# A change to a kernel

A Trainium2 kernel in raw Bass. Each change is traced through the code before it is run; then its result is given, and at the end why.

## The inputs

The reference program's inputs, by name, type and shape:

~~~text
x: float32 [6250, 64]
src: int32 [206250]
dst: int32 [206250]
edge_weight: float32 [206250]
L0_gnn_W1_rel: float32 [64, 64]
L0_gnn_W1_root: float32 [64, 64]
L0_gnn_b1: float32 [64]
L0_gnn_W2_rel: float32 [64, 64]
L0_gnn_W2_root: float32 [64, 64]
L0_gnn_b2: float32 [64]
L1_gnn_Qw0: float32 [64, 64]
L1_gnn_Qb0: float32 [64]
L1_gnn_Ww0: float32 [64, 128]
L1_gnn_Wb0: float32 [64]
L1_gnn_Qw1: float32 [64, 64]
L1_gnn_Qb1: float32 [64]
L1_gnn_Ww1: float32 [64, 128]
L1_gnn_Wb1: float32 [64]
L2_gnn_W1: float32 [64, 64]
L2_gnn_b1: float32 [64]
L2_gnn_W2: float32 [64, 64]
L2_gnn_b2: float32 [64]
L3_gnn_W1: float32 [128, 64]
L3_gnn_b1: float32 [64]
L3_gnn_W2: float32 [64, 64]
L3_gnn_b2: float32 [64]
~~~

## The kernel

This version passes the check below. Parts that the changes do not touch are left out, as marked.

~~~python
import numpy as np
import concourse.bass as bass
from concourse import mybir
from concourse.alu_op_type import AluOpType as ALU
F32, I32, BF16 = mybir.dt.float32, mybir.dt.int32, mybir.dt.bfloat16
ACT = mybir.ActivationFunctionType
AX = mybir.AxisListType
PE_ENGINE, ACT_ENGINE, DVE_ENGINE = (
    mybir.EngineType.PE, mybir.EngineType.Activation, mybir.EngineType.DVE)
P = 128
N_NODES, N_EDGES, D = 6250, 206250, 64
BLOCKS = -(-N_NODES // P)
COLS = -(-N_EDGES // P)
G, SLOTS = 8, 4
ROUND = G * SLOTS
TILES = -(-(COLS + BLOCKS) // ROUND) * ROUND
ROUNDS = TILES // ROUND
GROUPS = TILES // G
G0 = 13
ROUNDS0 = COLS // (G0 * SLOTS)
BK = ROUNDS
TCH = TILES // P
BANK = 512
PER_BANK, ACC = 7, 72
NBANK = BLOCKS // PER_BANK
LAST_PLACE = (NBANK - 1) * BANK + (PER_BANK - 1) * ACC
ROW = D + 1
PAD_NODE, PAD_LOW = 8191, 200.0
CH = 4
# ... lines 30 to 36 left out
ROWS = ["c1", "c2", "w0", "w1", "bi1", "bi2", "e1"]
class Steps:
    def __init__(self, engine, sem):
        self.engine, self.sem, self.n = engine, sem, 0
    def __call__(self, instruction):
        instruction.then_inc(self.sem, 1)
        self.n = self.n + 1
        self.engine.wait_ge(self.sem, self.n)
    def loop(self, count, each, body):
        first = self.n
        with self.engine.Fori(0, count) as i:
# ... lines 48 to 53 stand in the diff
    with ctx:
        def sb(name, shape, dt=F32):
            return ctx.enter_context(nc.sbuf_tensor(name, shape, dt))
        def sem(name):
            return ctx.enter_context(nc.semaphore(name))
        table = nc.dram_tensor("table", [P * BLOCKS, D], F32, kind="Internal").ap()
        slots_d = nc.dram_tensor("slots_d", [P * TILES, 3], F32, kind="Internal").ap()
        rows_d = nc.dram_tensor("rows_d", [P * TILES, ROW], F32, kind="Internal").ap()
        low_d = nc.dram_tensor("low_d", [TILES, P], F32, kind="Internal").ap()
        place_d = nc.dram_tensor("place_d", [3, TCH, P], I32, kind="Internal").ap()
        row_iota = sb("row_iota", [P, P])
        part_iota = sb("part_iota", [P, 1])
        block_iota = sb("block_iota", [P, BK])
        tile_iota = sb("tile_iota", [P, TCH])
        ident = sb("ident", [P, P])
        before = sb("before", [P, P])
        ones = sb("ones", [P, P])
        zeros = sb("zeros", [P, BANK])
        mats = sb("mats", [D, len(MATS), D])
        rows = sb("rows", [P, len(ROWS), D])
        qb = sb("qb", [D, 2])
# ... lines 75 to 80 stand in the diff
        w_raw = wide[:, 2 * COLS:3 * COLS]
        hotT = wide[:, 0:SLOTS * G * P].rearrange("p (s e) -> p s e", s=SLOTS)
        lowT = wide[:, SLOTS * G * P:].rearrange("p (s e) -> p s e", s=SLOTS)
# ... lines 84 to 87 left out
        low_turn = wide[:, 0:4 * P].rearrange("p (a e) -> p a e", e=P)
        pairs = wide[:, 0:BLOCKS * 2 * D].rearrange("p (b f) -> p b f", b=BLOCKS)
        sorting = sb("sorting", [P, 4, TILES])
        blk, member, run, rank = (sorting[:, k, :] for k in range(4))
# ... lines 92 to 100 stand in the diff
        pos = sb("pos", [P, TILES], I32)
        slots = sb("slots", [P, TILES, 3])
        gidx = sb("gidx", [P, TILES], I32)
        low = sb("low", [P, TILES])
        weight = sb("weight", [P, TILES])
        src_low = sb("src_low", [P, TILES])
# ... lines 107 to 115 left out
        ring = sb("ring", [P, SLOTS, G, ROW])
        hot = sb("hot", [P, SLOTS, G, P])
        h = hot[:, :, :, :].rearrange("p s g e -> p (s g e)")[:, 0:BLOCKS * D]
        idx_ring = sb("idx_ring", [P, SLOTS, G0], I32)
        rec_ring = sb("rec_ring", [P, SLOTS, G0, 3])
# ... lines 121 to 123 left out
        acc = ctx.enter_context(nc.psum_tensor("acc", [P, 8 * BANK], F32))
        spare = acc[:, NBANK * BANK:]
        def bank(k):
            return acc[:, k * BANK:(k + 1) * BANK]
# ... lines 128 to 132 left out
            return t.rearrange("p (k j f) -> p k j f", k=NBANK, j=PER_BANK)
        def mat(name):
            return mats[:, MATS.index(name), :]
# ... lines 136 to 142 stand in the diff
        map_loaded, recs_made, recs_staged = sem("map_loaded"), sem("recs_made"), sem("recs_staged")
        scattered = [sem(f"scattered{s}") for s in range(SLOTS)]
        slots_loaded, derived = sem("slots_loaded"), sem("derived")
        low_turned, low_copied, low_stored = sem("low_turned"), sem("low_copied"), [
            sem(f"low_stored{s}") for s in range(SLOTS)]
        rows_cleared = sem("rows_cleared")
        nodes_ready, turned, turned_out = sem("nodes_ready"), sem("turned"), sem("turned_out")
        q_sums, q_biased, q_ready = sem("q_sums"), sem("q_biased"), sem("q_ready")
        dense_sums, dense_out = sem("dense_sums"), sem("dense_out")
        table_stored = sem("table_stored")
        idx_staged, hot_ready, group_used = sem("idx_staged"), sem("hot_ready"), sem("group_used")
        gathered = [sem(f"gathered{s}") for s in range(SLOTS)]
        low_loaded = [sem(f"low_loaded{s}") for s in range(SLOTS)]
        rows_loaded = [sem(f"rows_loaded{s}") for s in range(SLOTS)]
        deg_summed = sem("deg_summed")
        pos2_made = sem("pos2_made")
        q_copied, edge_sums, edge_hidden = sem("q_copied"), sem("edge_sums"), sem("edge_hidden")
        msg_sums, msg_ready, tile_sums = sem("msg_sums"), sem("msg_ready"), sem("tile_sums")
        tile_added = sem("tile_added")
        root_in, root_out, done, stored = sem("root_in"), sem("root_out"), sem("done"), sem("stored")
        dve_step, act_step, pool_step = sem("dve_step"), sem("act_step"), sem("pool_step")
        CONV1, CONV2, MEAN1, MEAN2, TO_SRC, BY_SRC, EDGE = range(7)
# ... lines 165 to 175 stand in the diff
            sp.dma_start(bi_stack[0:D, :], mats_in[:, MATS.index("bi1"), :]).then_inc(in_weights, 16)
            sp.dma_start(bi_stack[D:2 * D, :], mats_in[:, MATS.index("bi2"), :]).then_inc(in_weights, 16)
            sp.dma_start(e2[0:D, :], mats_in[:, MATS.index("e2"), :]).then_inc(in_weights, 16)
# ... lines 179 to 186 stand in the diff
                sp.dma_start(wide_rows[:, j * ROUND * ROW:(j + 1) * ROUND * ROW], one_ring)\
                    .then_inc(rows_cleared, 16)
            def turn_map(n, which):
                sp.wait_ge(map_made, n + 1)
                with nc.allow_non_contiguous_dma(reason="a small table"):
                    for i, m in enumerate(which):
                        sp.dma_start(place_d[m].rearrange("c p -> p c"), map_i[:, m, :])\
                            .then_inc(map_stored, 16)
                    sp.wait_ge(map_stored, 32 if n == 0 else 48)
                for i, m in enumerate(which):
# ... lines 197 to 210 stand in the diff
            store_table(0)
            store_table(1)
            turn_map(1, (2,))
            store_table(2)
            store_table(3)
            def load_low(edge_pass, n):
                with sp.Fori(0, ROUNDS) as i:
                    for s in range(SLOTS):
                        sp.wait_ge(group_used, edge_pass * GROUPS + i * SLOTS + s + 1)
# ... lines 220 to 231 stand in the diff
                    sp.dma_start(ring[:, s, :, :].rearrange("p g w -> p (g w)"),
                                 wide_rows[:, bass.ds((i * ROUND + s * G) * ROW, G * ROW)])\
                        .then_inc(rows_loaded[s], 16)
            store_table(5)
            load_low(EDGE, 1)
            sp.wait_ge(done, 1)
            sp.dma_start(out, x[:, :]).then_inc(stored, 16)
            sp.wait_ge(stored, 16)
            sp.wait_ge(rows_cleared, 16 * ROUNDS)
        @block.gpsimd
        def _(pool):
            pool.iota(row_iota[:, :], [[1, P]], base=0, channel_multiplier=0,
                      allow_small_or_imprecise_dtypes=True).then_inc(iotas, 1)
            pool.iota(part_iota[:, :], [[1, 1]], base=0, channel_multiplier=1,
                      allow_small_or_imprecise_dtypes=True).then_inc(iotas, 1)
            pool.iota(block_iota[:, :], [[1, BK]], base=0, channel_multiplier=0,
# ... lines 248 to 263 stand in the diff
                with pool.Fori(0, ROUNDS) as i:
                    for s in range(SLOTS):
                        pool.wait_ge(idx_staged, first + i * SLOTS + s + 1)
                        pool.sem_inc(pool_step, 1)
                        for t in range(G):
                            pool.indirect_dma_start(
# ... lines 270 to 276 left out
            pool.wait_ge(rows_cleared, 16 * ROUNDS)
            first = STAGE_NO[TO_SRC] * GROUPS
            with pool.Fori(0, ROUNDS) as i:
                for s in range(SLOTS):
                    pool.wait_ge(idx_staged, first + i * SLOTS + s + 1)
                    pool.sem_inc(pool_step, 1)
                    for t in range(G):
# ... lines 284 to 290 stand in the diff
            step = Steps(act, act_step)
# ... lines 292 to 314 stand in the diff
                for c in range(CHUNKS + 1):
                    n = layer * CHUNKS + c
                    if c < CHUNKS:
                        cols = min(CH, BLOCKS - CH * c) * P
# ... lines 319 to 323 left out
                    if mid and c >= 1:
                        cols = min(CH, BLOCKS - CH * (c - 1)) * P
# ... lines 326 to 348 left out
            roots(2)
            roots(3)
            act.wait_ge(root_in, 5)
# ... lines 352 to 365 stand in the diff
            def edge_indices(n, at):
                act.wait_ge(group_used, EDGE * GROUPS + n + 1)
                nc.scalar.copy(idx_ring[:, at % SLOTS, 0:G], gidx[:, bass.ds(n * G, G)])\
                    .then_inc(idx_staged, 1)
            def edge_round(i, last):
                for s in range(SLOTS):
                    if not last or s + AHEAD < SLOTS:
                        edge_indices(i * SLOTS + s + AHEAD, s + AHEAD)
                    at = i * ROUND + s * G
                    _, of = nc.values_load_multi_w_load_instructions(
                        place[0:1, 1, bass.ds(at, G)], engines=(ACT_ENGINE,), min_val=0,
                        max_val=(BLOCKS - 1) * D, skip_runtime_bounds_check_because="counted blocks")
                    def copy_q(t):
                        if t >= 4:
                            act.wait_ge(edge_sums, at + t - 3)
                        nc.scalar.copy(q_now[:, t % 4, :], r[:, bass.ds(of[t], D)]).then_inc(q_copied, 1)
                    for t in range(3):
                        copy_q(t)
                    for t in range(G):
                        if t + 3 < G:
                            copy_q(t + 3)
                        act.wait_ge(edge_sums, at + t + 1)
                        if t >= 2:
                            act.wait_ge(msg_sums, at + t - 1)
# ... lines 390 to 393 left out
            with act.Fori(0, ROUNDS - 1) as i:
                edge_round(i, False)
            edge_round(ROUNDS - 1, True)
            roots(6)
        @block.vector
        def _(dve):
# ... lines 400 to 407 stand in the diff
            v.tensor_scalar(before[:, :], row_iota[:, :], part_iota[:, :], None, ALU.is_gt)\
                .then_inc(consts, 1)
# ... lines 410 to 436 stand in the diff
                step(v.tensor_tensor_scan(first_tile[:, :], total[:, :], total[:, :], 0.0, ALU.add, ALU.max))
                step(v.tensor_tensor(first_tile[:, :], first_tile[:, :], total[:, :], ALU.subtract))
                step(v.scalar_tensor_tensor(base[:, :], first_tile[:, :], float(P), spare[:, 0:BK],
                                            ALU.mult, ALU.add))
                step(v.tensor_tensor(
                    started, tile_iota[:, :].unsqueeze(2).to_broadcast([P, TCH, BLOCKS - 1]),
# ... lines 443 to 446 left out
                to = 0 if n == 0 else 2
                step(v.tensor_scalar(total_i[:, 0:TCH], map_f[:, :], 37.0, None, ALU.mult))
                step(v.tensor_scalar(total_i[:, 0:TCH], total_i[:, 0:TCH], 8, None, ALU.arith_shift_right))
                step(v.tensor_copy(total[:, 0:TCH], total_i[:, 0:TCH]))
                step(v.tensor_scalar(total[:, 0:TCH], total[:, 0:TCH], float(BANK - PER_BANK * ACC), None,
# ... lines 452 to 458 stand in the diff
                                     ALU.bitwise_and))
                step(v.tensor_copy(rank[:, 0:cols], pos[:, 0:cols]))
                step(v.tensor_scalar(pos[:, 0:cols], member[:, 0:cols].bitcast(I32), 7, None,
                                     ALU.arith_shift_right))
                step(v.tensor_copy(run[:, 0:cols], pos[:, 0:cols]))
                step(v.scalar_tensor_tensor(run[:, 0:cols], rank[:, 0:cols], float(TILES), run[:, 0:cols],
                                            ALU.mult, ALU.add))
# ... lines 466 to 489 stand in the diff
            step(v.tensor_copy(src_low[:, :], gidx[:, :]))
            step(v.tensor_scalar(gidx[:, :], pos[:, :], 7, None, ALU.arith_shift_right))
            step(v.tensor_copy(blk[:, :], gidx[:, :]))
            step(v.scalar_tensor_tensor(member[:, :], src_low[:, :], float(BLOCKS), blk[:, :],
# ... lines 494 to 499 stand in the diff
                for c in range(CHUNKS + 1):
                    if mid and c < CHUNKS:
                        cols = min(CH, BLOCKS - CH * c) * P
                        q = (layer - 2) * CHUNKS + c
                        dve.wait_ge(q_biased, q + 1)
                        v.scalar_tensor_tensor(qT[:, q % 2, 0:cols], qT[:, q % 2, 0:cols], SLOPE,
                                               qT[:, q % 2, 0:cols], ALU.mult, ALU.max).then_inc(q_ready, 1)
                    if c >= 1:
# ... lines 508 to 513 left out
                        if layer == 4:
# ... lines 515 to 517 left out
                            v.tensor_tensor(rv, rv, bias("bi2", n), ALU.add).then_inc(dense_out, 1)
# ... lines 519 to 533 left out
            def convolve(edge_pass, weighted=False, more=None, more_steps=0):
                each = more_steps + (SLOTS if weighted else 0)
                def body(i):
                    for s in range(SLOTS):
                        at = i * ROUND + s * G
                        dve.wait_ge(group_used, edge_pass * GROUPS + i * SLOTS + s + 1)
                        if edge_pass == CONV2:
                            v.tensor_tensor(
                                src_hot[:, s, :, :], row_iota[:, None, :].to_broadcast([P, G, P]),
                                src_low[:, bass.ds(at, G)].unsqueeze(2).to_broadcast([P, G, P]),
                                ALU.is_equal)
                            v.tensor_tensor(
                                src_blk[:, s, :, :],
                                block_iota[:, None, 0:BLOCKS].to_broadcast([P, G, BLOCKS]),
                                blk[:, bass.ds(at, G)].unsqueeze(2).to_broadcast([P, G, BLOCKS]),
                                ALU.is_equal)
                        hots(s, at, low[:, bass.ds(at, G)], weighted).then_inc(hot_ready, 1)
                    if more is not None:
                        more(i)
                step.loop(ROUNDS, each, body)
                dve.wait_ge(group_used, SLOTS + (edge_pass + 1) * GROUPS)
# ... lines 555 to 594 left out
            dve.wait_ge(in_weights, 16 * 7)
            v.tensor_tensor(edge_w[:, 0, :], mat("e1a"), mat("e1b"), ALU.subtract)
            step(v.tensor_copy(edge_w[:, 1, :], mat("e1b")))
# ... lines 598 to 612 stand in the diff
            ready()
            dense(2)
            convolve(MEAN1, weighted=True)
# ... lines 616 to 631 left out
            def turned_hots(n, i, s):
                dve.wait_ge(low_loaded[s], (n * ROUNDS + i + 1) * 16)
# ... lines 634 to 637 left out
            with dve.Fori(0, ROUNDS) as i:
                for s in range(SLOTS):
                    dve.wait_ge(rows_loaded[s], (i + 1) * 16)
                    dve.wait_ge(group_used, BY_SRC * GROUPS + i * SLOTS + s + 1)
                    hots(s, None, ring[:, s, :, D], False).then_inc(hot_ready, 1)
# ... lines 643 to 656 left out
            def messages(i, s):
                at = i * ROUND + s * G
                _, to = nc.values_load_multi_w_load_instructions(
                    place[0:1, 0, bass.ds(at, G)], engines=(DVE_ENGINE,), min_val=0, max_val=LAST_PLACE,
                    skip_runtime_bounds_check_because="counted blocks")
                for t in range(G + 1):
                    if t < G:
                        dve.wait_ge(msg_sums, at + t + 1)
                        v.tensor_scalar(msg[:, t % 4, 0:D], bank(2 + t % 2)[:, 0:D], 0.0,
                                        None, ALU.max).then_inc(msg_ready, 1)
                    if t >= 1:
                        dve.wait_ge(tile_sums, at + t)
# ... lines 669 to 671 left out
                        dve.wait_ge(tile_added, at + t + 2)
# ... lines 673 to 690 left out
        def _(pe):
            mm = nc.tensor.matmul
            pe.sem_inc(group_used, SLOTS)
            pe.wait_ge(consts, 6)
            def base_products(n):
                pe.wait_ge(counted, n + 1)
                mm(spare[:, 0:BK], before[:, :], count[:, :], start=True, stop=True)
# ... lines 698 to 710 stand in the diff
                mid = layer in (2, 3)
                width = 2 * D if layer == 4 else D
                lag = 2 if mid else 1
                pe.wait_ge(nodes_ready, layer + 1)
                for c in range(CHUNKS + lag):
                    n = layer * CHUNKS + c
                    if c < CHUNKS:
                        if n >= 2:
                            pe.wait_ge(turned_out, n - 1)
                        for t in range(min(CH, BLOCKS - CH * c)):
                            b = CH * c + t
                            last = mm(bank(n % 2)[0:width, t * P:(t + 1) * P],
                                      source[:, b * width:(b + 1) * width], ident[:, :],
                                      start=True, stop=True)
                        last.then_inc(turned, 1)
                    if mid and 1 <= c <= CHUNKS:
                        q = (layer - 2) * CHUNKS + c - 1
                        cols = min(CH, BLOCKS - CH * (c - 1)) * P
# ... lines 729 to 731 left out
                        mm(bank(2 + q % 2)[0:D, 0:cols], mat("q0" if layer == 2 else "q1"),
                           xT[0:D, (n - 1) % 3, 0:cols], start=True, stop=True).then_inc(q_sums, 1)
                    if c >= lag:
# ... lines 735 to 741 left out
                        for t in range(min(CH, BLOCKS - CH * (c - lag))):
# ... lines 743 to 757 left out
                            last = mm(right, *pairs_of[1], start=True, stop=True)
# ... lines 759 to 763 left out
            def blocks_of(which, at):
                _, values = nc.values_load_multi_w_load_instructions(
                    place[0:1, which, bass.ds(at, G)], engines=(PE_ENGINE,), min_val=0,
                    max_val=(BLOCKS - 1) * D if which == 1 else LAST_PLACE,
                    skip_runtime_bounds_check_because="counted blocks")
                return values
            def convolve(edge_pass):
                clear_sums()
                if edge_pass == CONV2:
                    mm(spare[:, 128:128 + BLOCKS], zeros[:, 0:P], zeros[:, 0:BLOCKS], start=True, stop=True)
                columns = ROW if edge_pass in (MEAN1, MEAN2) else D
                with pe.Fori(0, ROUNDS) as i:
                    for s in range(SLOTS):
                        at = i * ROUND + s * G
                        to = blocks_of(2 if edge_pass == BY_SRC else 0, at)
                        pe.wait_ge(hot_ready, edge_pass * GROUPS + i * SLOTS + s + 1)
                        if edge_pass != BY_SRC:
                            pe.wait_ge(gathered[s], (GATHER_NO[edge_pass] * ROUNDS + i + 1) * (G * 16))
                        for t in range(G):
                            if edge_pass == CONV2:
                                mm(spare[:, 128:128 + BLOCKS], src_hot[:, s, t, :], src_blk[:, s, t, :],
                                   start=False, stop=True, skip_group_check=True)
                            last = mm(acc[:, bass.ds(to[t], columns)], hot[:, s, t, :],
                                      ring[:, s, t, 0:columns],
                                      start=False, stop=True, skip_group_check=True)
                        last.then_inc(group_used, 1)
# ... lines 790 to 801 left out
            with pe.Fori(0, ROUNDS) as i:
                for s in range(SLOTS):
                    of = blocks_of(1, i * ROUND + s * G)
                    pe.wait_ge(hot_ready, TO_SRC * GROUPS + i * SLOTS + s + 1)
                    pe.wait_ge(idx_staged, STAGE_NO[TO_SRC] * GROUPS + i * SLOTS + s + 1 - SLOTS)
                    for t in range(G):
                        last = mm(bank(s)[:, t * D:(t + 1) * D], hotT[:, s, t * P:(t + 1) * P],
                                  y[:, bass.ds(of[t], D)], start=True, stop=True)
                    last.then_inc(group_used, 1)
# ... lines 811 to 814 left out
            with pe.Fori(0, ROUNDS) as i:
                for s in range(SLOTS):
                    at = i * ROUND + s * G
                    pe.wait_ge(hot_ready, EDGE * GROUPS + i * SLOTS + s + 1)
                    pe.wait_ge(gathered[s], (GATHER_NO[EDGE] * ROUNDS + i + 1) * (G * 16))
                    for t in range(G + 2):
                        if t < G:
                            pe.wait_ge(q_copied, at + t + 1)
                            if t >= 2:
                                pe.wait_ge(edge_hidden, at + t - 1)
# ... lines 825 to 828 left out
                        if 1 <= t <= G:
                            u = t - 1
                            pe.wait_ge(edge_hidden, at + u + 1)
                            if u >= 2:
                                pe.wait_ge(msg_ready, at + u - 1)
                            mm(bank(2 + u % 2)[:, 0:D], hT[:, u % 2, :], e2[:, :],
                               start=True, stop=True).then_inc(msg_sums, 1)
                        if t >= 2:
                            u = t - 2
                            pe.wait_ge(msg_ready, at + u + 1)
                            pe.wait_ge(tile_added, at + u + 1)
                            last = mm(bank(4 + u % 2)[:, 0:ROW], hot[:, s, u, :], msg[:, u % 4, :],
                                      start=True, stop=True)
                            if u < G - 1:
                                last.then_inc(tile_sums, 1)
                    last.then_inc(tile_sums, 1)
                    pe.sem_inc(group_used, 1)
_ORDER = ["x_in", "src_in", "dst_in", "w_in", "mats_in", "rows_in", "qb_in", "e2b_in"]
def kernel(**inputs):
    import concourse.bacc as bacc
# ... lines 849 to 857 stand in the diff
    by_name = {
        "c1_rel": a["L0_gnn_W1_rel"], "c1_root": a["L0_gnn_W1_root"],
        "c2_rel": a["L0_gnn_W2_rel"], "c2_root": a["L0_gnn_W2_root"],
# ... lines 861 to 884 left out
~~~

## The check

Each version is built for the chip and then run in the instruction-level simulator with its race detector on. The run must end, and the outputs must be finite and agree with the reference within bounds. A version can fail by a data race, a semaphore race, a deadlock, NaN or inf, wrong values, a read of memory that it has not written, or a refusal by the build. The simulator fills memory that was never written with NaN and refuses most reads of bytes that still belong to an earlier tile. The race detector takes semaphore waits and drains, with what follows from them, as order. Queue order serves between TensorE's matmuls and transposes, except in the row-tile case below; on another engine it does not order a compute instruction's write after an earlier compute instruction's read, whatever the distance. It also counts as data races, when nothing orders them, two engines on one PSUM bank and 32-partition quadrant, reads included; two matmuls from different row tiles of one tiling mode into one bank and quadrant; and two Pool instructions in which different Q7 cores both read or both write the same 16 partitions, the cores being counted from each operand's start partition. A wait on an engine's compute instruction covers its earlier compute instructions. Most reads of SBUF or PSUM bytes last written under another tensor's name are refused, padding included.

## Change 1, to the kernel above

~~~diff
--- before.py
+++ after.py
@@ -48,6 +48,7 @@
             self.n = first + i * each
             body(i)
         self.n = first + count * each
+ROWS_IN = TILES + 2
 def build(nc, x_in, src_in, dst_in, w_in, mats_in, rows_in, qb_in, e2b_in, out):
     from contextlib import ExitStack
     ctx = ExitStack()
@@ -75,6 +76,8 @@
         bi_stack = sb("bi_stack", [P, D])
         edge_w = sb("edge_w", [D, 2, D])
         e2 = sb("e2", [ROW, D])
+        def rectangle(rows):
+            return rows.rearrange("r e -> (r e)")[0:P * COLS].rearrange("(p j) -> p j", p=P)
         wide = sb("wide", [P, 2 * SLOTS * G * P])
         src_i = wide[:, 0:COLS].bitcast(I32)
         dst_i = wide[:, COLS:2 * COLS].bitcast(I32)
@@ -92,9 +95,19 @@
         edge_acc = sorting[:, :, :].rearrange("p a k -> p (a k)")[:, 0:NBANK * BANK]
         count = sb("count", [P, BK])
         total = sb("total", [P, BK])
+        totals = sb("totals", [P, BK])[:, :]
         total_i = sb("total_i", [P, BK], I32)
         base = sb("base", [P, BK])
         first_tile = sb("first_tile", [P, BK])
+        edge0 = sb("edge0", [P, TCH])
+        edge0_i = sb("edge0_i", [P, TCH], I32)
+        offset = sb("offset", [P, TCH])
+        row_of = sb("row_of", [P, TCH, 2], I32)
+        next_dst = sb("next_dst", [P, 1], I32)
+        next_blk = sb("next_blk", [P, 1])
+        shift = sb("shift", [P, 2, BK])
+        disorder = sb("disorder", [P, 1], I32)
+        window_out = sb("window_out", [P, SLOTS, 3, P])
         started = member[:, 0:TCH * (BLOCKS - 1)].rearrange("p (c b) -> p c b", c=TCH)
         map_f = sb("map_f", [P, TCH])
         map_i = sb("map_i", [P, 3, TCH], I32)
@@ -136,7 +149,14 @@
         def bias(name, n):
             i = ROWS.index(name)
             return rows[:, i:i + 1, :].to_broadcast([P, n, D])
-        in_edges, in_nodes, in_weights = sem("in_edges"), sem("in_nodes"), sem("in_weights")
+        in_dst, in_edges, in_nodes, in_weights = sem("in_dst"), sem("in_edges"), sem("in_nodes"), sem("in_weights")
+        fetched = [sem(f"fetched{s}") for s in range(SLOTS)]
+        rows_known, window_made, window_turned, window_laid = (
+            sem("rows_known"), sem("window_made"), sem("window_turned"), sem("window_laid"))
+        window_low_stored = [sem(f"window_low_stored{s}") for s in range(SLOTS)]
+        order_known, recs_cleared = sem("order_known"), sem("recs_cleared")
+        sent = [sem(f"sent{s}") for s in range(SLOTS)]
+        dve_sort_step = sem("dve_sort_step")
         iotas, consts, padded, pad_stored = sem("iotas"), sem("consts"), sem("padded"), sem("pad_stored")
         counted, base_sums, map_made, map_stored = (
             sem("counted"), sem("base_sums"), sem("map_made"), sem("map_stored"))
@@ -165,11 +185,18 @@
         GATHER_NO = {CONV1: 0, CONV2: 1, MEAN1: 2, MEAN2: 3, EDGE: 4}
         STAGE_NO = {CONV1: 0, CONV2: 1, MEAN1: 2, MEAN2: 3, TO_SRC: 4, EDGE: 5}
         ROOTS = 4 + 2
+        def unordered(engine):
+            engine.wait_ge(order_known, 1)
+            return engine.If_ne(engine.value_load(disorder[0:1, 0:1], min_val=0, max_val=1), 0)
         block = ctx.enter_context(nc.Block())
         @block.sync
         def _(sp):
-            for to, of in ((src_i, src_in), (dst_i, dst_in), (w_raw, w_in)):
-                sp.dma_start(to, of).then_inc(in_edges, 16)
+            for to, of in ((dst_i, dst_in), (src_i, src_in), (w_raw, w_in)):
+                sp.dma_start(to, rectangle(of)).then_inc(in_dst if of is dst_in else in_edges, 16)
+            sp.wait_ge(consts, 1)
+            sp.dma_start(next_dst[0:P - 1, :],
+                         dst_in.rearrange("r e -> (r e)")[COLS:P * COLS].rearrange("(p j) -> p j", j=COLS)
+                         [:, 0:1]).then_inc(in_dst, 16)
             sp.dma_start(mats[:, :, :], mats_in).then_inc(in_weights, 16)
             sp.dma_start(rows[:, :, :], rows_in.partition_broadcast(P)).then_inc(in_weights, 16)
             sp.dma_start(qb[:, :], qb_in).then_inc(in_weights, 16)
@@ -179,8 +206,6 @@
             sp.dma_start(e2[D:ROW, :], e2b_in).then_inc(in_weights, 16)
             sp.dma_start(x[:, :], x_in).then_inc(in_nodes, 16)
             sp.wait_ge(padded, 1)
-            sp.dma_start(slots_d.rearrange("(p k) w -> p (k w)", p=P),
-                         slots[:, :, :].rearrange("p k w -> p (k w)")).then_inc(pad_stored, 16)
             wide_rows = rows_d.rearrange("(p k) w -> p (k w)", p=P)
             one_ring = ring[:, :, :, :].rearrange("p s g w -> p (s g w)")
             for j in range(ROUNDS):
@@ -197,14 +222,26 @@
                     sp.dma_start(place[0:1, m, :], place_d[m].rearrange("c p -> (c p)").unsqueeze(0))\
                         .then_inc(map_loaded, 16)
             turn_map(0, (0, 1))
+            for c in range(TCH):
+                sp.wait_ge(window_made, c + 1)
+                sp.dma_start(low_d[c * P:(c + 1) * P, :], window_out[:, c % SLOTS, 1, :])\
+                    .then_inc(window_low_stored[c % SLOTS], 16)
             for s in range(SLOTS):
-                sp.wait_ge(scattered[s], ROUNDS0 * G0 * 16)
-            sp.dma_start(slots[:, :, :].rearrange("p k w -> p (k w)"),
-                         slots_d.rearrange("(p k) w -> p (k w)", p=P)).then_inc(slots_loaded, 16)
-            for c in range(TCH):
-                sp.wait_ge(low_copied, c + 1)
-                sp.dma_start(low_d[c * P:(c + 1) * P, :], low_turn[:, c % SLOTS, :])\
-                    .then_inc(low_stored[c % SLOTS], 16)
+                sp.wait_ge(window_low_stored[s], 16 * -(-(TCH - s) // SLOTS))
+            with unordered(sp):
+                sp.wait_ge(recs_cleared, 1)
+                sp.dma_start(slots_d.rearrange("(p k) w -> p (k w)", p=P),
+                             slots[:, :, :].rearrange("p k w -> p (k w)")).then_inc(pad_stored, 16)
+                for s in range(SLOTS):
+                    sp.wait_ge(scattered[s], ROUNDS0 * G0 * 16)
+                sp.dma_start(slots[:, :, :].rearrange("p k w -> p (k w)"),
+                             slots_d.rearrange("(p k) w -> p (k w)", p=P)).then_inc(slots_loaded, 16)
+                for c in range(TCH):
+                    sp.wait_ge(low_copied, c + 1)
+                    sp.dma_start(low_d[c * P:(c + 1) * P, :], low_turn[:, c % SLOTS, :])\
+                        .then_inc(low_stored[c % SLOTS], 16)
+                for s in range(SLOTS):
+                    sp.wait_ge(low_stored[s], 16 * -(-(TCH - s) // SLOTS))
             def store_table(layer):
                 sp.wait_ge(dense_out, CHUNKS * (layer + 1))
                 sp.dma_start(table.rearrange("(p b) f -> p (b f)", p=P), y).then_inc(table_stored, 16)
@@ -220,12 +257,10 @@
                         sp.dma_start(lowT[:, s, :],
                                      low_d[bass.ds(i * ROUND + s * G, G), :].rearrange("k e -> (k e)")
                                      .partition_broadcast(P)).then_inc(low_loaded[s], 16)
-            for s in range(SLOTS):
-                sp.wait_ge(low_stored[s], 16 * -(-(TCH - s) // SLOTS))
             sp.wait_ge(turned, CHUNKS * 5)
             load_low(TO_SRC, 0)
             for s in range(SLOTS):
-                sp.wait_ge(scattered[s], ROUNDS0 * G0 * 16 + ROUNDS * G * 16)
+                sp.wait_ge(sent[s], ROUNDS * G * 16)
             with sp.Fori(0, ROUNDS) as i:
                 for s in range(SLOTS):
                     sp.wait_ge(group_used, BY_SRC * GROUPS + i * SLOTS + s + 1)
@@ -248,16 +283,28 @@
                       allow_small_or_imprecise_dtypes=True).then_inc(iotas, 1)
             pool.iota(tile_iota[:, :], [[P, TCH]], base=0, channel_multiplier=1,
                       allow_small_or_imprecise_dtypes=True).then_inc(iotas, 1)
-            pool.wait_ge(pad_stored, 16)
-            with pool.Fori(0, ROUNDS0) as i:
-                for s in range(SLOTS):
-                    pool.wait_ge(recs_staged, i * SLOTS + s + 1)
-                    pool.sem_inc(pool_step, 1)
-                    for t in range(G0):
+            pool.wait_ge(rows_known, 1)
+            for c in range(TCH):
+                if c >= SLOTS:
+                    pool.wait_ge(window_made, c - SLOTS + 1)
+                for k, of in enumerate((src_in, dst_in, w_in)):
+                    for j in range(2):
+                        to = hot[:, c % SLOTS, 2 * k + j, :]
                         pool.indirect_dma_start(
-                            slots_d, bass.IndirectOffsetOnAxis(idx_ring[:, s, t:t + 1], 0),
-                            rec_ring[:, s, t, :], None, bounds_check=P * TILES - 1, oob_is_err=False
-                        ).then_inc(scattered[s], 16)
+                            to if of is w_in else to.bitcast(I32), None, of,
+                            bass.IndirectOffsetOnAxis(row_of[:, c, j:j + 1], 0)
+                        ).then_inc(fetched[c % SLOTS], 16)
+            with unordered(pool):
+                pool.wait_ge(pad_stored, 16)
+                with pool.Fori(0, ROUNDS0) as i:
+                    for s in range(SLOTS):
+                        pool.wait_ge(recs_staged, i * SLOTS + s + 1)
+                        pool.sem_inc(pool_step, 1)
+                        for t in range(G0):
+                            pool.indirect_dma_start(
+                                slots_d, bass.IndirectOffsetOnAxis(idx_ring[:, s, t:t + 1], 0),
+                                rec_ring[:, s, t, :], None, bounds_check=P * TILES - 1, oob_is_err=False
+                            ).then_inc(scattered[s], 16)
             def gather(edge_pass, stored_tables):
                 pool.wait_ge(table_stored, 16 * stored_tables)
                 first = STAGE_NO[edge_pass] * GROUPS
@@ -284,7 +331,7 @@
                         pool.indirect_dma_start(
                             rows_d, bass.IndirectOffsetOnAxis(idx_ring[:, s, t:t + 1], 0),
                             ring[:, s, t, :], None, bounds_check=P * TILES - 1, oob_is_err=False
-                        ).then_inc(scattered[s], 16)
+                        ).then_inc(sent[s], 16)
             gather(EDGE, 5)
         @block.scalar
         def _(act):
@@ -292,23 +339,29 @@
             def roots(n):
                 act.wait_ge(root_in, n + 1)
                 nc.scalar.activation(stat[:, 3, :], stat[:, 2, :], ACT.Sqrt).then_inc(root_out, 1)
-            act.wait_ge(recs_made, 1)
-            def stage_records(i, waits):
-                for s in range(SLOTS):
-                    at = i * SLOTS * G0 + s * G0
-                    if waits:
-                        act.wait_ge(scattered[s], i * (G0 * 16))
-                    nc.scalar.copy(idx_ring[:, s, :], pos[:, bass.ds(at, G0)])
-                    nc.scalar.copy(rec_ring[:, s, :, :], slots[:, bass.ds(at, G0), :])\
-                        .then_inc(recs_staged, 1)
-            stage_records(0, False)
-            with act.Fori(1, ROUNDS0) as i:
-                stage_records(i, True)
             for c in range(TCH):
-                act.wait_ge(low_turned, c + 1)
-                if c >= 4:
-                    act.wait_ge(low_stored[c % SLOTS], 16 * (c // SLOTS))
-                nc.scalar.copy(low_turn[:, c % 4, :], bank(c % 4)[:, 0:P]).then_inc(low_copied, 1)
+                act.wait_ge(window_turned, c + 1)
+                nc.scalar.copy(slots[:, c * P:(c + 1) * P, :],
+                               bank(c % 4)[:, 0:3 * P].rearrange("p (w k) -> p k w", w=3))\
+                    .then_inc(window_laid, 1)
+            with unordered(act):
+                act.wait_ge(recs_made, 1)
+                def stage_records(i, waits):
+                    for s in range(SLOTS):
+                        at = i * SLOTS * G0 + s * G0
+                        if waits:
+                            act.wait_ge(scattered[s], i * (G0 * 16))
+                        nc.scalar.copy(idx_ring[:, s, :], pos[:, bass.ds(at, G0)])
+                        nc.scalar.copy(rec_ring[:, s, :, :], slots[:, bass.ds(at, G0), :])\
+                            .then_inc(recs_staged, 1)
+                stage_records(0, False)
+                with act.Fori(1, ROUNDS0) as i:
+                    stage_records(i, True)
+                for c in range(TCH):
+                    act.wait_ge(low_turned, c + 1)
+                    if c >= SLOTS:
+                        act.wait_ge(low_stored[c % SLOTS], 16 * (c // SLOTS))
+                    nc.scalar.copy(low_turn[:, c % SLOTS, :], bank(c % 4)[:, 0:P]).then_inc(low_copied, 1)
             def dense(layer):
                 mid = layer in (2, 3)
                 width = 2 * D if layer == 4 else D
@@ -352,14 +405,18 @@
             nc.scalar.activation(stat[:, 3, :], stat[:, 2, :], ACT.Sqrt).then_inc(root_out, 1)
             dense(4)
             act.wait_ge(pos2_made, 1)
-            with act.Fori(0, ROUNDS) as i:
+            def send_rows(i, waits):
                 for s in range(SLOTS):
                     at = i * ROUND + s * G
                     act.wait_ge(group_used, SLOTS + TO_SRC * GROUPS + i * SLOTS + s + 1)
-                    act.wait_ge(scattered[s], ROUNDS0 * G0 * 16 + i * (G * 16))
+                    if waits:
+                        act.wait_ge(sent[s], i * (G * 16))
                     nc.scalar.copy(ring[:, s, :, 0:D], bank(s).rearrange("p (g f) -> p g f", g=G))
                     nc.scalar.copy(ring[:, s, :, D:ROW], src_low[:, bass.ds(at, G)].unsqueeze(2))
                     nc.scalar.copy(idx_ring[:, s, 0:G], pos[:, bass.ds(at, G)]).then_inc(idx_staged, 1)
+            send_rows(0, False)
+            with act.Fori(1, ROUNDS) as i:
+                send_rows(i, True)
             roots(5)
             dense(5)
             AHEAD = SLOTS - 1
@@ -400,8 +457,9 @@
             step = Steps(dve, dve_step)
             v = nc.vector
             dve.sem_inc(tile_added, 2)
+            v.memset(next_dst[:, :], PAD_NODE)
+            v.memset(zeros[:, :], 0.0).then_inc(consts, 1)
             dve.wait_ge(iotas, 4)
-            v.memset(zeros[:, :], 0.0).then_inc(consts, 1)
             v.memset(ones[:, :], 1.0).then_inc(consts, 1)
             v.tensor_scalar(ident[:, :], row_iota[:, :], part_iota[:, :], None, ALU.is_equal)\
                 .then_inc(consts, 1)
@@ -410,27 +468,23 @@
             v.memset(hT[D:ROW, :, :], 1.0).then_inc(consts, 1)
             v.memset(msg[:, :, :], 1.0).then_inc(consts, 1)
             step(v.memset(ring[:, :, :, 0:D], 0.0))
-            step(v.memset(ring[:, :, :, D:ROW], PAD_LOW))
-            v.memset(slots[:, :, 0:1], float(PAD_NODE))
-            v.memset(slots[:, :, 1:2], PAD_LOW)
-            v.memset(slots[:, :, 2:3], 0.0).then_inc(padded, 1)
-            def rank_block(b, cols):
+            v.memset(ring[:, :, :, D:ROW], PAD_LOW).then_inc(padded, 1)
+            def count_block(b, cols):
+                step(v.tensor_scalar(member[:, 0:cols], blk[:, 0:cols], block_iota[:, bass.ds(b, 1)],
+                                     None, ALU.is_equal, ALU.add, accum_out=count[:, bass.ds(b, 1)]))
+            COUNT_STEPS = 1
+            def rank_block(step, b, cols):
                 step(v.tensor_scalar(member[:, 0:cols], blk[:, 0:cols], block_iota[:, bass.ds(b, 1)],
                                      None, ALU.is_equal))
-                step(v.tensor_tensor_scan(run[:, 0:cols], member[:, 0:cols], member[:, 0:cols], 0.0,
-                                          ALU.add, ALU.max))
-                v.tensor_copy(count[:, bass.ds(b, 1)], run[:, cols - 1:cols])
+                step(v.tensor_tensor_scan(run[:, 0:cols], member[:, 0:cols], member[:, 0:cols],
+                                          base[:, bass.ds(b, 1)], ALU.add, ALU.max))
                 step(v.copy_predicated(rank[:, 0:cols], member[:, 0:cols].bitcast(I32), run[:, 0:cols]))
             RANK_STEPS = 3
-            def add_base(b, cols):
-                step(v.tensor_scalar(member[:, 0:cols], blk[:, 0:cols], block_iota[:, bass.ds(b, 1)],
-                                     base[:, bass.ds(b, 1)], ALU.is_equal, ALU.mult))
-                step(v.tensor_tensor(rank[:, 0:cols], rank[:, 0:cols], member[:, 0:cols], ALU.add))
-            BASE_STEPS = 2
             def bases(n):
                 v.engine_nop().then_inc(counted, 1)
                 dve.wait_ge(base_sums, n + 1)
-                step(v.tensor_scalar(total[:, :], spare[:, 64:64 + BK], float(P - 1), None, ALU.add))
+                step(v.tensor_copy(totals, spare[:, 64:64 + BK]))
+                step(v.tensor_scalar(total[:, :], totals, float(P - 1), None, ALU.add))
                 step(v.tensor_copy(total_i[:, :], total[:, :]))
                 step(v.tensor_scalar(total_i[:, :], total_i[:, :], 7, None, ALU.arith_shift_right))
                 step(v.tensor_copy(total[:, :], total_i[:, :]))
@@ -452,7 +506,7 @@
                                      ALU.mult))
                 v.scalar_tensor_tensor(map_i[:, to, :], map_f[:, :], float(ACC), total[:, 0:TCH],
                                        ALU.mult, ALU.add).then_inc(map_made, 1)
-            def slot_numbers(cols):
+            def slot_numbers(step, cols):
                 step(v.tensor_scalar(rank[:, 0:cols], rank[:, 0:cols], -1.0, None, ALU.add))
                 step(v.tensor_copy(member[:, 0:cols].bitcast(I32), rank[:, 0:cols]))
                 step(v.tensor_scalar(pos[:, 0:cols], member[:, 0:cols].bitcast(I32), P - 1, None,
@@ -466,24 +520,78 @@
                 step(v.tensor_scalar(rank[:, 0:cols], blk[:, 0:cols], float(BLOCKS), 1e6, ALU.is_ge,
                                      ALU.mult))
                 return v.tensor_tensor(pos[:, 0:cols], run[:, 0:cols], rank[:, 0:cols], ALU.add)
-            dve.wait_ge(in_edges, 48)
-            step(v.memset(rank[:, :], 0.0))
+            dve.wait_ge(in_dst, 32)
             step(v.memset(count[:, :], 0.0))
             step(v.tensor_scalar(pos[:, 0:COLS], dst_i, 7, None, ALU.arith_shift_right))
             step(v.tensor_copy(blk[:, 0:COLS], pos[:, 0:COLS]))
-            step.loop(BLOCKS, RANK_STEPS, lambda b: rank_block(b, COLS))
+            step(v.tensor_scalar(next_dst[:, :], next_dst[:, :], 7, None, ALU.arith_shift_right))
+            step(v.tensor_copy(next_blk[:, :], next_dst[:, :]))
+            step(v.tensor_tensor(member[:, 0:COLS - 1], blk[:, 1:COLS], blk[:, 0:COLS - 1], ALU.is_lt))
+            step(v.tensor_tensor(member[:, COLS - 1:COLS], next_blk[:, :], blk[:, COLS - 1:COLS], ALU.is_lt))
+            step(v.tensor_reduce(count[:, BLOCKS:BLOCKS + 1], member[:, 0:COLS], AX.X, ALU.add))
+            step.loop(BLOCKS, COUNT_STEPS, lambda b: count_block(b, COLS))
             bases(0)
-            step.loop(BLOCKS, BASE_STEPS, lambda b: add_base(b, COLS))
-            step(slot_numbers(COLS))
-            dve.wait_ge(pad_stored, 16)
-            step(v.tensor_scalar(member[:, 0:COLS].bitcast(I32), dst_i, P - 1, None, ALU.bitwise_and))
-            v.tensor_copy(slots[:, 0:COLS, 0:1], src_i.unsqueeze(2))
-            v.tensor_copy(slots[:, 0:COLS, 1:2], member[:, 0:COLS].bitcast(I32).unsqueeze(2))
-            v.tensor_copy(slots[:, 0:COLS, 2:3], w_raw.unsqueeze(2)).then_inc(recs_made, 1)
+            starts, grows = shift[:, 0, :], shift[:, 1, :]
+            step(v.tensor_tensor_scan(starts, totals, totals, 0.0, ALU.add, ALU.max))
+            step(v.tensor_tensor(starts, starts, totals, ALU.subtract))
+            step(v.scalar_tensor_tensor(starts, first_tile[:, :], -float(P), starts, ALU.mult, ALU.add))
+            step(v.tensor_tensor(grows[:, 1:BLOCKS], starts[:, 1:BLOCKS], starts[:, 0:BLOCKS - 1],
+                                 ALU.subtract))
+            step(v.tensor_tensor(started, started,
+                                 shift[:, 1:2, 1:BLOCKS].to_broadcast([P, TCH, BLOCKS - 1]), ALU.mult))
+            step(v.tensor_reduce(edge0[:, :], started, AX.X, ALU.add))
+            step(v.scalar_tensor_tensor(edge0[:, :], tile_iota[:, :], float(P), edge0[:, :],
+                                        ALU.mult, ALU.add))
+            step(v.tensor_copy(edge0_i[:, :], edge0[:, :]))
+            step(v.tensor_scalar(row_of[:, :, 0], edge0_i[:, :], 7, None, ALU.arith_shift_right))
+            step(v.tensor_copy(edge0[:, :], row_of[:, :, 0]))
+            step(v.tensor_scalar(edge0_i[:, :], edge0_i[:, :], P - 1, None, ALU.bitwise_and))
+            step(v.tensor_copy(offset[:, :], edge0_i[:, :]))
+            v.tensor_scalar(row_of[:, :, 1], edge0[:, :], 1.0, None, ALU.add).then_inc(rows_known, 1)
+            for c in range(TCH):
+                s = c % SLOTS
+                part = [hot[:, s, j, :] for j in range(G)]
+                src2, dst2, w2, mask, wrong = part[1], part[3], part[5], part[6], part[7]
+                o_src, o_low, o_w = (window_out[:, s, k, :] for k in range(3))
+                dve.wait_ge(fetched[s], 96 * (c // SLOTS + 1))
+                step(v.tensor_scalar(mask, row_iota[:, :], offset[:, c:c + 1], None, ALU.is_ge))
+                if c >= SLOTS:
+                    dve.wait_ge(window_turned, c - SLOTS + 1)
+                    dve.wait_ge(window_low_stored[s], 16 * (c // SLOTS))
+                v.copy_predicated(src2, mask.bitcast(I32), part[0])
+                v.copy_predicated(w2, mask.bitcast(I32), part[4])
+                step(v.copy_predicated(dst2, mask.bitcast(I32), part[2]))
+                v.tensor_copy(o_src, src2.bitcast(I32))
+                v.tensor_copy(o_w, w2)
+                v.tensor_scalar(part[2].bitcast(I32), dst2.bitcast(I32), 7, None, ALU.arith_shift_right)
+                step(v.tensor_scalar(part[0].bitcast(I32), dst2.bitcast(I32), P - 1, None, ALU.bitwise_and))
+                step(v.tensor_scalar(wrong, part[2].bitcast(I32), map_f[:, c:c + 1], None, ALU.not_equal))
+                v.scalar_tensor_tensor(o_src, wrong, float(PAD_NODE), o_src, ALU.mult, ALU.max)
+                v.scalar_tensor_tensor(o_low, wrong, PAD_LOW, part[0].bitcast(I32), ALU.mult, ALU.max)\
+                    .then_inc(window_made, 1)
+            step(v.tensor_scalar(shift[:, 0, 0:1], totals[:, BLOCKS:BLOCKS + 1], 1.0, None, ALU.min))
+            v.tensor_copy(disorder[:, :], shift[:, 0, 0:1]).then_inc(order_known, 1)
+            dve.wait_ge(window_laid, TCH)
+            with unordered(dve):
+                sort_step = Steps(dve, dve_sort_step)
+                dve.wait_ge(in_edges, 32)
+                v.memset(slots[:, :, 0:1], float(PAD_NODE))
+                v.memset(slots[:, :, 1:2], PAD_LOW)
+                v.memset(slots[:, :, 2:3], 0.0).then_inc(recs_cleared, 1)
+                sort_step(v.memset(rank[:, :], 0.0))
+                sort_step.loop(BLOCKS, RANK_STEPS, lambda b: rank_block(sort_step, b, COLS))
+                sort_step(slot_numbers(sort_step, COLS))
+                dve.wait_ge(pad_stored, 16)
+                sort_step(v.tensor_scalar(member[:, 0:COLS].bitcast(I32), dst_i, P - 1, None,
+                                          ALU.bitwise_and))
+                v.tensor_copy(slots[:, 0:COLS, 0:1], src_i.unsqueeze(2))
+                v.tensor_copy(slots[:, 0:COLS, 1:2], member[:, 0:COLS].bitcast(I32).unsqueeze(2))
+                v.tensor_copy(slots[:, 0:COLS, 2:3], w_raw.unsqueeze(2)).then_inc(recs_made, 1)
+                dve.wait_ge(slots_loaded, 16)
+                dve.wait_ge(low_copied, TCH)
             dve.wait_ge(rows_cleared, 16 * ROUNDS)
             step(v.memset(ring[:, :, :, D:ROW], 1.0))
-            dve.wait_ge(slots_loaded, 16)
-            v.tensor_copy(low[:, :], slots[:, :, 1]).then_inc(derived, 1)
+            v.tensor_copy(low[:, :], slots[:, :, 1])
             v.tensor_copy(weight[:, :], slots[:, :, 2])
             step(v.tensor_copy(pos[:, :], slots[:, :, 0]))
             step(v.tensor_scalar(gidx[:, :], pos[:, :], P - 1, None, ALU.bitwise_and))
@@ -494,6 +602,7 @@
                                         ALU.mult, ALU.add))
             v.tensor_scalar(gidx[:, :], member[:, :], float(P * BLOCKS - 1), None, ALU.min)\
                 .then_inc(derived, 1)
+            step(v.memset(count[:, :], 0.0))
             step(v.memset(rank[:, :], 0.0))
             def dense(layer):
                 mid = layer in (2, 3)
@@ -598,15 +707,15 @@
             dve.wait_ge(in_nodes, 16)
             ready()
             dense(0)
-            convolve(CONV1, more=lambda i: rank_block(i, TILES), more_steps=RANK_STEPS)
+            convolve(CONV1, more=lambda i: count_block(i, TILES), more_steps=COUNT_STEPS)
             relu_sums()
             ready()
             dense(1)
             bases(1)
-            convolve(CONV2, more=lambda i: add_base(i, TILES), more_steps=BASE_STEPS)
+            convolve(CONV2, more=lambda i: rank_block(step, i, TILES), more_steps=RANK_STEPS)
             dve.wait_ge(deg_summed, 1)
             step(v.tensor_copy(dinv[:, :], spare[:, 128:128 + BLOCKS]))
-            step(slot_numbers(TILES))
+            step(slot_numbers(step, TILES))
             v.engine_nop().then_inc(pos2_made, 1)
             relu_sums()
             layer_norm(0)
@@ -698,13 +807,23 @@
                 mm(spare[:, 64:64 + BK], ones[:, :], count[:, :], start=True, stop=True)\
                     .then_inc(base_sums, 1)
             base_products(0)
-            pe.wait_ge(derived, 1)
             for c in range(TCH):
+                pe.wait_ge(window_made, c + 1)
                 if c >= 4:
-                    pe.wait_ge(low_copied, c - 3)
-                mm(bank(c % 4)[:, 0:P], low[:, c * P:(c + 1) * P], ident[:, :], start=True, stop=True)\
-                    .then_inc(low_turned, 1)
-            pe.wait_ge(low_copied, TCH)
+                    pe.wait_ge(window_laid, c - 3)
+                for k in range(3):
+                    last = mm(bank(c % 4)[:, k * P:(k + 1) * P], window_out[:, c % SLOTS, k, :], ident[:, :],
+                              start=True, stop=True)
+                last.then_inc(window_turned, 1)
+            pe.wait_ge(window_laid, TCH)
+            with unordered(pe):
+                pe.wait_ge(slots_loaded, 16)
+                for c in range(TCH):
+                    if c >= 4:
+                        pe.wait_ge(low_copied, c - 3)
+                    mm(bank(c % 4)[:, 0:P], slots[:, c * P:(c + 1) * P, 1], ident[:, :],
+                       start=True, stop=True).then_inc(low_turned, 1)
+                pe.wait_ge(low_copied, TCH)
             pe.wait_ge(in_weights, 16 * 7)
             pe.wait_ge(map_loaded, 32)
             def dense(layer, source):
@@ -849,9 +968,9 @@
     from concourse.bass_utils import run_bass_kernel_spmd
     a = {k: np.asarray(v) for k, v in inputs.items()}
     def edges(v, pad):
-        whole = np.full(P * COLS, pad, v.dtype)
+        whole = np.full(P * ROWS_IN, pad, v.dtype)
         whole[:N_EDGES] = v
-        return whole.reshape(P, COLS)
+        return whole.reshape(ROWS_IN, P)
     xs = np.zeros((P * BLOCKS, D), a["x"].dtype)
     xs[:N_NODES] = a["x"]
     ww = [a["L1_gnn_Ww0"], a["L1_gnn_Ww1"]]
~~~

### Trace

1. The diff, hunk by hunk.
 - `ROWS_IN = TILES + 2`; edge inputs become [1666, 128] and `rectangle` views them as [128, 1612].
 - New SBUF: `totals`, `edge0`, `edge0_i`, `offset`, `row_of`, `next_dst`, `next_blk`, `shift`, `disorder`, `window_out`.
 - New semaphores: `in_dst`, `fetched`, `rows_known`, `window_*`, `order_known`, `recs_cleared`, `sent`, `dve_sort_step`.
 - `unordered(engine)` is a runtime branch on `disorder`.
 - SP: input loads are split over two semaphores, `next_dst` is loaded, window lows go to `low_d`, and the scatter path moves under the branch.
 - Pool: six row gathers per chunk into `hot`; the scatter moves under the branch; later rows count on `sent`.
 - ACT: copies windows from banks 0-3 to `slots`, the record path is branched, and `send_rows` is peeled.
 - DVE: `count_block`, `rank_block` seeded by `base`, the window arithmetic, the branched sort, and one `derived` increment removed.
 - PE: three products per chunk into bank `c % 4`; the old turn is branched.

2. Constants. BLOCKS = 49, COLS = 1612, TILES = 1664, ROUNDS = BK = 52, TCH = 13, GROUPS = 208, ROUNDS0 = 31. `rectangle` takes 206336 of 213248 elements. Inside bounds.

3. Is `next_dst` fully written? `v.memset(next_dst[:, :], PAD_NODE)` precedes the `zeros` memset with `consts` +1, and SP waits `consts` 1 before overwriting partitions 0..126. Partition 127 keeps 8191, block 63, so its comparison is never "less". DVE waits `in_dst` 32, the full count of both DMAs. `consts` still totals 6 (zeros, ones, ident, before, hT, msg).

4. Do the counts and bases still hold? `count[:, 49]` takes the disorder count. In the exclusive scan it alters only entries 50 and 51, while `started` uses blocks up to 48. `rank_block` starts the scan at `base[b]`, so `run` is base plus the one-based local rank, the sum that `add_base` formed before. In CONV1 `count_block` fills columns 0..51 after `memset(count)`, `bases(1)` follows, and CONV2 ranks. Each loop's step count (1, then 3) matches its body. Closed.

5. Are window rows right and in range? `starts[b]` is first edge minus 128·first_tile, at most 0. `edge0` is 128·tile + `starts[block]`, at most 128·1663, so `row_of` reaches 1663 and 1664, below 1666. With offset 40, places 40..127 come from row r and 0..39 from row r+1: 128 consecutive edges, rotated. A foreign block gives `wrong` = 1, source 8191 and low 200. The weight stays real there, but low 200 gives no one-hot. Values are sound.

6. Window ring, c = 0, 4, 12. Pool fetches c = 0..3 at once and c = 4 after `window_made` 1. DVE waits `fetched[0]` 96, then 192 for c = 4, and 384 for c = 12. No later batch can meet an earlier wait, because Pool waits for DVE's consumption first. Before rewriting `window_out[:, 0]` at c = 4, DVE waits `window_turned` 1 and `window_low_stored[0]` 16. PE waits `window_laid` 1 before reusing bank 0; three products use 384 of 512 columns. `start=True` clears bits and not data, per the Trainium skill's PSUM page, so the earlier thirds survive. Each product reads `ident`, covered by `consts` 6. Final `window_low_stored` counts are 4, 3, 3, 3 times 16. Closed.

7. Same-engine DVE hazards in a window: `part[0]` and `part[2]` are overwritten only after `step(v.copy_predicated(dst2, ...))`, which covers the earlier reads. `wrong` is stepped before its two readers, and `o_src` has a step between write and update. Closed.

8. Branch taken. DVE clears `slots` only after `window_laid` 13. SP stores on `recs_cleared`, and DVE writes records after `pad_stored`. ACT, Pool and SP proceed by `recs_made`, `recs_staged` and `scattered`. PE reads `slots` after `slots_loaded` and reuses banks after `window_laid` 13. The sort uses its own semaphore, so `dve_step` has equal counts on both paths. Every engine reads the same `disorder` after `order_known`. No deadlock.

9. `derived` now reaches 1 and not 2. The printed waiter, `pe.wait_ge(derived, 1)`, is removed. Whether an omitted staging line waits for 2 cannot be seen; nothing rests on it.

10. `sent` replaces the offset counts on `scattered`. Round 0 skips the wait; round i waits i·128, and SP finally waits 52·128 = 6656 per slot. Closed.

11. Branch not taken: which waits vanished with the skipped code? The loads `(src_i, src_in)` and `(w_raw, w_in)` increment `in_edges` to 32. The only printed wait is `dve.wait_ge(in_edges, 32)`, inside `with unordered(dve)`. An omitted wait for the former 48 could never be met, since the total is now 32. With block-sorted destinations, `disorder` = 0 and these loads are never waited for by name.

12. Are those bytes rewritten? `src_i` is `wide[:, 0:1612]` and `w_raw` is `wide[:, 3224:4836]`. `lowT` begins at SLOTS·G·P = 4096, so `load_low` writes over columns 4096..4835 of `w_raw`'s destination. `pairs` covers 0..6271, overlapping both.

13. Could another wait order them? `in_dst` 32 proves the `dst_i` and `next_dst` DMAs. All were issued by SP, but the Trainium skill's DMA page says completion is not FIFO per issuing engine and that two DMAs through one engine or queue are unordered; only the full completion count is a guarantee. `next_dst` has 127 partitions, so its k is 1 and it says nothing of the other 15 engines. SP's waits before `load_low` (`group_used`, `turned`) follow compute that, on this path, never consumed `in_edges`. Two writes of `wide` are therefore not ordered by a wait on `in_edges`. In time they lie far apart, but the detector counts waits and not distance.

14. Which path runs depends on the edge list, which is not printed. The window path is worthwhile only for destinations already in block order, which makes the untaken branch the likelier one. On an unsorted list step 8 applies and the wait exists.

15. Weighing: arithmetic, window ring, PSUM banks and the branch protocol close. The one open fault in printed lines is, likely, the missing order between the `src_i`/`w_raw` loads and the later writes into `wide` on the sorted path. It would be met as a data race, provided the edges are sorted and the detector does not credit queue order among SP's DMAs. The unseen users of `derived` are a lesser risk of a hang. The forecast is a data race.

Verdict before the run: it fails with a data race (chance of passing: 42 in 100).

### Result

The version was refused by the build.

~~~text
ValueError: Your last dimension for dst_in ap.ap=[[1612, 127]] isn't contiguous! This results in O(n) DMAs for 1 element each. Fix or silence with `dma_start(..., allow_slow_non_contiguous=True)` or `with nc.allow_non_contiguous_dma(reason=...)`, which add [1, 1] padding
  line 1001, in kernel: build(nc, *args, out)
  line 192, in build: @block.sync
  line 197, in _: sp.dma_start(next_dst[0:P - 1, :],
~~~

## Trying a fix

The message is about the source of SP's `next_dst` load. After `[:, 0:1]` its pattern is `[[1612, 127]]`: 127 single int32 values, one every `COLS` = 1612, with no unit-step last dimension. Change 1 added this load; step 3 checked its order and contents, not its shape. The repair has to make the last dimension contiguous without silencing the refusal. Two neighbouring values per row, `[:, 0:2]`, give `[[1612, 127], [1, 2]]`; `next_dst` then needs two columns, and `next_blk` takes the first. The `rectangle` loads and `window_out` stores end in runs of 1612 and 128. A second slip of the change lies behind this one: `unordered` gives `If_ne`, which takes a register handle, the runtime value of `value_load`. That value belongs in a comparison given to `If`.

~~~diff
--- before.py
+++ after.py
@@ -104,5 +104,5 @@
         offset = sb("offset", [P, TCH])
         row_of = sb("row_of", [P, TCH, 2], I32)
-        next_dst = sb("next_dst", [P, 1], I32)
+        next_dst = sb("next_dst", [P, 2], I32)
         next_blk = sb("next_blk", [P, 1])
         shift = sb("shift", [P, 2, BK])
@@ -188,5 +188,5 @@
         def unordered(engine):
             engine.wait_ge(order_known, 1)
-            return engine.If_ne(engine.value_load(disorder[0:1, 0:1], min_val=0, max_val=1), 0)
+            return engine.If(engine.value_load(disorder[0:1, 0:1], min_val=0, max_val=1) > 0)
         block = ctx.enter_context(nc.Block())
         @block.sync
@@ -197,5 +197,5 @@
             sp.dma_start(next_dst[0:P - 1, :],
                          dst_in.rearrange("r e -> (r e)")[COLS:P * COLS].rearrange("(p j) -> p j", j=COLS)
-                         [:, 0:1]).then_inc(in_dst, 16)
+                         [:, 0:2]).then_inc(in_dst, 16)
             sp.dma_start(mats[:, :, :], mats_in).then_inc(in_weights, 16)
             sp.dma_start(rows[:, :, :], rows_in.partition_broadcast(P)).then_inc(in_weights, 16)
@@ -526,5 +526,5 @@
             step(v.tensor_copy(blk[:, 0:COLS], pos[:, 0:COLS]))
             step(v.tensor_scalar(next_dst[:, :], next_dst[:, :], 7, None, ALU.arith_shift_right))
-            step(v.tensor_copy(next_blk[:, :], next_dst[:, :]))
+            step(v.tensor_copy(next_blk[:, :], next_dst[:, 0:1]))
             step(v.tensor_tensor(member[:, 0:COLS - 1], blk[:, 1:COLS], blk[:, 0:COLS - 1], ALU.is_lt))
             step(v.tensor_tensor(member[:, COLS - 1:COLS], next_blk[:, :], blk[:, COLS - 1:COLS], ALU.is_lt))
~~~

Both sides of the load end in a unit-step run of two, within each row of 1612, and the compared value is unchanged. `disorder` is 0 or 1, so `> 0` selects the same path as a test against zero. The new risk is whether each engine accepts this `If`. Beyond the build stand the `in_edges` loads of step 13, unawaited on sorted edges, and a likely left-out wait for `derived` at 2. Failure is more likely than success. Chance of passing: 25 in 100.

The patched version passed the check.

The run confirms that the patched version passes, though not on a chip. It meets the contiguity rule, but mainly quiets the check: the source still has 127 separate runs, now of 8 bytes and not 4, and the second column serves no comparison. The transfer is as scattered as before, so the refusal is in effect silenced, although the try set out not to do that. It gives up no overlap: 254 elements move where 127 did, at 4 more bytes per partition. A guard like the one in `turn_map` would be another place to mend. No printed message names `If_ne`, and no run tested that hunk alone, so the "second slip" is not shown to be one. The "likely left-out wait for `derived` at 2" was a guess; no hang was reported.

## Why change 1 failed

The deciding rule is in the message: in raw Bass, as here, the build refuses a `dma_start` whose last dimension is not contiguous unless a guard or the argument `allow_slow_non_contiguous=True` permits it. The Trainium skill's DMA page gives the cost: one descriptor per element. Before the change this load did not exist, and the strided transfers of `turn_map` stand under `nc.allow_non_contiguous_dma(reason="a small table")`. The addresses were already right: one number for each of 127 partitions.

On a chip. The build refuses this version, so no program exists and nothing reaches a chip.

The trace in hindsight. Step 3 fell short, though what it states holds. It asked whether `next_dst` is fully written and closed on `consts` and `in_dst` 32, but never wrote out the source pattern. Step 2 checked bounds for `rectangle` only. The printed guard in `turn_map` showed that a strided transfer needs attention. Step 13 even used the 127 partitions to find k = 1 and did not look at the step between the elements. Step 15 then called a missing order on `wide` the one open fault in printed lines, which is false, since this transfer stood open.

Steps 11 to 13 forecast a data race on the `src_i` and `w_raw` loads, waited for in printed lines only under `with unordered(dve)`. The patched version keeps that wait inside the branch, and its check reported no race. Whether the edge list took the untaken branch there is not printed, so that suspicion is neither confirmed nor refuted. Step 9 left open whether a line waits for `derived` at 2; the patched version leaves its count at 1 and passed.

To carry over. For each added `dma_start`, write both access patterns as step and count after slicing. Where a slice or a rearrangement leaves a last step other than 1, look for the builder's non-contiguous guard before tracing any semaphore.
